# A change to a kernel

A Trainium2 kernel in Tile for eight cores. Each change is traced through the code before it is run; then its result is given, and at the end why.

## The inputs

From the reference program:

~~~python
kernel_name = 'mk_xattn_ffn_d1_seqx_r8_21a750'
~~~

The reference program's inputs, by name, type and shape, before any split over the cores:

~~~text
x: bfloat16 [16, 128, 256]
ctx_2048: bfloat16 [16, 128, 256]
L0_xattn_Wq: bfloat16 [256, 256]
L0_xattn_Wk: bfloat16 [64, 256]
L0_xattn_Wv: bfloat16 [64, 256]
L0_xattn_Wfc: bfloat16 [256, 256]
L0_xattn_bfc: bfloat16 [256]
L0_ffn_w_router: bfloat16 [256, 16]
L0_ffn_we1: bfloat16 [16, 256, 128]
L0_ffn_we3: bfloat16 [16, 256, 128]
L0_ffn_we2: bfloat16 [16, 128, 256]
L0_ffn_ws1: bfloat16 [256, 512]
L0_ffn_ws3: bfloat16 [256, 512]
L0_ffn_ws2: bfloat16 [512, 256]
~~~

## The kernel

This version passes the check below.

~~~python
from contextlib import ExitStack
from concourse import bass, libnrt, mybir
BF = mybir.dt.bfloat16
F32 = mybir.dt.float32
ACT = mybir.ActivationFunctionType
ALU = mybir.AluOpType
AX = mybir.AxisListType
ENG = mybir.EngineType
CORES = ("core_a", "core_b", "hbm")
D = 256
E = 16
SHIFT = 32.0
def input_shard_spec():
    return {
        "x": (CORES, None, None),
        "ctx_2048": (CORES, None, None),
    }
def kernel(tc, ins, outs):
    nc = tc.nc
    out = outs[0]
    with (
        tc.sbuf_pool(name="const", bufs=1) as cp,
        tc.sbuf_pool(name="work", bufs=2) as wp,
        tc.psum_pool(name="sm", bufs=2) as psm,
        tc.psum_pool(name="avp", bufs=1) as pav,
        tc.psum_pool(name="flp", bufs=1) as pfl,
        ExitStack() as late,
    ):
        early = ExitStack()
        pbig = early.enter_context(tc.psum_pool(name="big", bufs=2))
        ph = []
        def ctile(shape, dt, name):
            return cp.tile(shape, dt, name=name)
        xt = ctile([128, 2, D], BF, "xt")
        ct = ctile([128, 2, D], BF, "ct")
        wq = ctile([128, 2, D], BF, "wq")
        wk = ctile([64, D], BF, "wk")
        wv = ctile([64, D], BF, "wv")
        wfc = ctile([128, 2, D], BF, "wfc")
        bfc = ctile([128, D], BF, "bfc")
        wr = ctile([128, 2, E], BF, "wr")
        we1 = ctile([128, E, 2, 128], BF, "we1")
        we3 = ctile([128, E, 2, 128], BF, "we3")
        we2 = ctile([128, E, D], BF, "we2")
        ws1 = ctile([128, 2, 512], BF, "ws1")
        ws3 = ctile([128, 2, 512], BF, "ws3")
        ws2 = ctile([128, 4, D], BF, "ws2")
        nc.sync.dma_start(out=xt[:, 0], in_=ins["x"][0])
        nc.scalar.dma_start(out=ct[:], in_=ins["ctx_2048"][:].rearrange("b p d -> p b d"))
        nc.sync.dma_start(out=wk[:], in_=ins["L0_xattn_Wk"][:])
        nc.sync.dma_start(out=wq[:], in_=ins["L0_xattn_Wq"][:].rearrange("(t p) d -> p t d", p=128))
        nc.sync.dma_start(out=xt[:, 1], in_=ins["x"][1])
        nc.sync.dma_start(out=wv[:], in_=ins["L0_xattn_Wv"][:])
        ident = ctile([128, 128], BF, "ident")
        mk4 = ctile([128, 4, 4], F32, "mk4")
        mask = ctile([128, 4], F32, "mask")
        shift = ctile([128, 1], F32, "shift")
        nhalf = ctile([128, 1], F32, "nhalf")
        dummy = ctile([1, 1], F32, "dummy")
        vaug = ctile([128, 2, 8, 9], BF, "vaug")
        def dma_weights():
            nc.sync.dma_start(out=wfc[:], in_=ins["L0_xattn_Wfc"][:].rearrange("(t p) d -> p t d", p=128))
            nc.sync.dma_start(out=bfc[:], in_=ins["L0_xattn_bfc"][:].unsqueeze(0).broadcast_to([128, D]))
            nc.sync.dma_start(out=wr[:], in_=ins["L0_ffn_w_router"][:].rearrange("(p t) e -> p t e", t=2))
            nc.sync.dma_start(out=ws1[:], in_=ins["L0_ffn_ws1"][:].rearrange("(p t) h -> p t h", t=2))
            nc.sync.dma_start(out=ws3[:], in_=ins["L0_ffn_ws3"][:].rearrange("(p t) h -> p t h", t=2))
            nc.sync.dma_start(out=ws2[:], in_=ins["L0_ffn_ws2"][:].rearrange("(t p) d -> p t d", p=128))
            for q in range(4):
                es = slice(4 * q, 4 * q + 4)
                nc.sync.dma_start(out=we1[:, es], in_=ins["L0_ffn_we1"][es].rearrange("e (p t) h -> p e t h", t=2))
                nc.sync.dma_start(out=we3[:, es], in_=ins["L0_ffn_we3"][es].rearrange("e (p t) h -> p e t h", t=2))
                nc.sync.dma_start(out=we2[:, es], in_=ins["L0_ffn_we2"][es].rearrange("e p d -> p e d"))
        dma_weights()
        def w(shape, dt, tag, bufs=2):
            return wp.tile(shape, dt, name=tag, tag=tag, bufs=bufs)
        def sm(shape, dt, name):
            return psm.tile(shape, dt, name=name, tag="sm")
        def avt(shape, dt, name):
            return pav.tile(shape, dt, name=name, tag="av")
        zt = ctile([128, 512], BF, "zt")
        scr = []
        def fill(n, cols=128):
            if not scr:
                scr.append(pfl.tile([128, 512], F32, name="fill", tag="fill"))
            for _ in range(n):
                nc.tensor.matmul(scr[0][:, 0:cols], lhsT=zt[:, 0:128], rhs=zt[:, 0:cols], start=True, stop=True)
        def bn(src):
            st = w([128, 6], F32, "st")
            nc.vector.bn_stats(st[:], src)
            return st
        def aggr(st):
            mv = w([128, 2], F32, "mv")
            nc.vector.bn_aggr(mv[:], st[:])
            return mv
        def rstd(mv):
            rs = w([128, 1], F32, "rs")
            nc.vector.tensor_scalar_add(rs[:], mv[:, 1:2], 1e-5)
            nc.gpsimd.tensor_tensor(out=rs[:], in0=rs[:], in1=nhalf[:], op=ALU.pow)
            return rs
        def sub_mean(src, mv):
            xc = w([128, D], BF, "xc")
            nc.vector.tensor_scalar(out=xc[:], in0=src, scalar1=mv[:, 0:1], scalar2=None, op0=ALU.subtract)
            return xc
        def center(src, st):
            mv = aggr(st)
            rs = rstd(mv)
            return sub_mean(src, mv), rs
        def diag(rs):
            dg = w([128, 128], BF, "dg")
            nc.vector.tensor_scalar(out=dg[:], in0=ident[:], scalar1=rs[:], scalar2=None, op0=ALU.mult)
            return dg
        def flat(t):
            return t[:].rearrange("p a b -> p (a b)")
        ctT = ctile([128, 2, 2, 128], BF, "ctT")
        wkT = ctile([128, 2, 8, 4, 8], BF, "wkT")
        wvT = ctile([128, 2, 64], BF, "wvT")
        wqT = ctile([128, 2, 2, 128], BF, "wqT")
        wfcT = ctile([128, 2, 2, 128], BF, "wfcT")
        kTm = ctile([128, 2, 2, 4, 128], BF, "kTm")
        qT = ctile([128, 2, 2, 128], BF, "qT")
        mask_b = mask[:].unsqueeze(2).broadcast_to([128, 4, 128])
        def ctx_T(b):
            ps = sm([128, 2, 128], BF, "ctps") if b == 0 else avt([128, 2, 128], BF, "ctps")
            for kt in range(2):
                nc.tensor.transpose(ps[:, kt], ct[:, b, kt * 128:(kt + 1) * 128], ident[:])
            nc.scalar.copy(ctT[:, b], ps[:])
        def wk_T():
            ps = sm([128, 2, 64], BF, "wkps")
            for kt in range(2):
                nc.tensor.transpose(ps[:, kt], wk[:, kt * 128:(kt + 1) * 128], ident[0:64, 0:64])
            for kt in range(2):
                nc.vector.tensor_copy(wkT[:, kt], ps[:, kt].rearrange("p (g d) -> p g d", d=8)
                                      .unsqueeze(2).broadcast_to([128, 8, 4, 8]))
        def wv_T():
            ps = sm([128, 2, 64], BF, "wvps")
            for kt in range(2):
                nc.tensor.transpose(ps[:, kt], wv[:, kt * 128:(kt + 1) * 128], ident[0:64, 0:64])
            nc.vector.tensor_copy(wvT[:], ps[:])
        wqps = {}
        def wq_T(ft):
            ps = pbig.tile([128, 2, 128], BF, name="wqps", tag="big")
            for kt in range(2):
                nc.tensor.transpose(ps[:, kt], wq[:, ft, kt * 128:(kt + 1) * 128], ident[:])
            wqps[ft] = ps
        def wq_copy(ft):
            nc.scalar.copy(wqT[:, ft], wqps[ft][:])
        def wfc_T():
            scr.clear()
            ps = pfl.tile([128, 4, 128], BF, name="wfps", tag="fill")
            for i in range(4):
                nc.tensor.transpose(ps[:, i], wfc[:, i % 2, (i // 2) * 128:(i // 2 + 1) * 128], ident[:])
            nc.vector.tensor_copy(wfcT[:].rearrange("p a b c -> p (a b c)"), flat(ps))
        def v_proj(b):
            ps = sm([128, 64], F32, "vps")
            for kt in range(2):
                nc.tensor.matmul(ps[:], lhsT=ctT[:, b, kt], rhs=wvT[:, kt], start=kt == 0, stop=kt == 1)
            nc.vector.tensor_copy(vaug[:, b, :, 0:8], ps[:].rearrange("p (g d) -> p g d", d=8))
        def k_mm(ps, b, gs):
            for kt in range(2):
                nc.tensor.matmul(ps, lhsT=wkT[:, kt, gs * 4:(gs + 1) * 4].rearrange("p g r d -> p (g r d)"),
                                 rhs=ctT[:, b, kt], start=kt == 0, stop=kt == 1)
        kps0 = {}
        def k_proj0(gs):
            kps0[gs] = (avt if gs == 0 else sm)([128, 128], F32, "kps")
            k_mm(kps0[gs][:], 0, gs)
        def k_mask_dve(gs):
            nc.vector.tensor_tensor(out=kTm[:, 0, gs], in0=kps0[gs][:].unsqueeze(1).broadcast_to([128, 4, 128]),
                                    in1=mask_b, op=ALU.mult)
        def k_mask_act(gs, hh):
            nc.scalar.activation(out=kTm[:, 0, gs, hh], in_=kps0[gs][:], func=ACT.Copy, scale=mask[:, hh:hh + 1])
        def k_proj1():
            ps = avt([128, 2, 128], F32, "kps1")
            for gs in range(2):
                k_mm(ps[:, gs], 1, gs)
            kt1 = w([128, 2, 128], BF, "kt1", bufs=1)
            nc.vector.tensor_copy(kt1[:], ps[:])
            for gs in range(2):
                nc.gpsimd.tensor_tensor(out=kTm[:, 1, gs], in0=kt1[:, gs].unsqueeze(1).broadcast_to([128, 4, 128]),
                                        in1=mask_b, op=ALU.mult)
        xnTs = {}
        def xn_T(b, xc, dg):
            ps = sm([128, 2, 128], F32, "xnps")
            for kt in range(2):
                nc.tensor.matmul(ps[:, kt], lhsT=xc[:, kt * 128:(kt + 1) * 128], rhs=dg[:], start=True, stop=True)
            xnT = w([128, 2, 128], BF, "xnT")
            nc.vector.tensor_copy(xnT[:], ps[:])
            xnTs[b] = xnT
        def q_mm(ps, b, gs):
            for kt in range(2):
                nc.tensor.matmul(ps, lhsT=wqT[:, gs, kt], rhs=xnTs[b][:, kt], start=kt == 0, stop=kt == 1)
        def q_proj0(gs):
            ps = sm([128, 128], F32, "qps")
            q_mm(ps[:], 0, gs)
            nc.vector.tensor_copy(qT[:, 0, gs], ps[:])
        def q_proj1():
            ps = sm([128, 2, 128], F32, "qps1")
            for gs in range(2):
                q_mm(ps[:, gs], 1, gs)
            nc.vector.tensor_copy(qT[:, 1], ps[:])
        exs = {}
        avs = {}
        def scores(b, c):
            gs, gp = divmod(c, 2)
            sc = pbig.tile([128, 2, 4, 128], F32, name="sc", tag="big")
            for hh in range(4):
                for j in range(2):
                    r = 32 * (gp * 2 + j)
                    nc.tensor.matmul(sc[:, j, hh], lhsT=kTm[r:r + 32, b, gs, hh], rhs=qT[r:r + 32, b, gs],
                                     start=True, stop=True)
            ex = w([128, 8, 128], BF, "ex", bufs=8)
            nc.scalar.activation(out=flat(ex), in_=sc[:].rearrange("p a b c -> p (a b c)"), func=ACT.Exp,
                                 scale=8 ** -0.5, bias=shift[:])
            exs[b, c] = ex
        def av(b, c):
            if c == 0:
                avs[b] = [avt([128, 16, 9], F32, "av")]
            if c == 2:
                avs[b].append(sm([128, 16, 9], F32, "avB"))
            t, h0 = avs[b][c // 2], 8 * (c % 2)
            for j in range(2):
                for hh in range(4):
                    nc.tensor.matmul(t[:, h0 + j * 4 + hh], lhsT=exs[b, c][:, j * 4 + hh],
                                     rhs=vaug[:, b, c * 2 + j], start=True, stop=True)
        oTs = {}
        def attn_rec(b, part):
            nc.vector.reciprocal(recs[:, b, 16 * part:16 * part + 16], avs[b][part][:, :, 8])
        def attn_out(b, part):
            o = w([128, 16, 8], BF, f"o{part}")
            rec = recs[:, b, 16 * part:16 * part + 16]
            nc.vector.tensor_tensor(out=o[:], in0=avs[b][part][:, :, 0:8],
                                    in1=rec.unsqueeze(2).broadcast_to([128, 16, 8]), op=ALU.mult)
            os_[b, part] = o
        os_ = {}
        recs = ctile([128, 2, 32], F32, "recs")
        clamped = ctile([128, 2, 32], F32, "clamped")
        fine = ctile([128, 1], F32, "fine")
        onec = ctile([128, 1], F32, "onec")
        flag = ctile([1, 1], mybir.dt.int32, "flag")
        def guard_a():
            nc.gpsimd.tensor_scalar(out=clamped[:], in0=recs[:], scalar1=1e-25, scalar2=1e30, op0=ALU.max, op1=ALU.min)
        def guard_b():
            nc.vector.scalar_tensor_tensor(out=clamped[:], in0=clamped[:], scalar=1.0, in1=recs[:], op0=ALU.mult,
                                           op1=ALU.is_equal, accum_out=fine[:])
        def guard_c():
            ps = pfl.tile([1, 1], F32, name="flps", tag="fill")
            nc.tensor.matmul(ps[:], lhsT=fine[:], rhs=onec[:], start=True, stop=True)
            nc.vector.tensor_scalar(out=flag[:], in0=ps[:], scalar1=8192.0, scalar2=None, op0=ALU.not_equal)
        ops_ = {}
        def attn_T(b, gs):
            ops_[b] = sm([128, 128], BF, "ops")
            nc.tensor.transpose(ops_[b][:], os_[b, gs][:].rearrange("p a b -> p (a b)"), ident[:])
        def oT_copy(b, gs):
            oTs[b, gs] = w([128, 128], BF, f"oT{gs}")
            nc.vector.tensor_copy(oTs[b, gs][:], ops_[b][:])
        xTs, cws, fpss = {}, {}, {}
        xs = [ctile([128, D], F32, f"x1{b}") for b in range(2)]
        def fc_pre(b):
            fps = sm([128, D], F32, "fps")
            nc.tensor.matmul(fps[:], lhsT=ident[:], rhs=xt[:, b], start=True, stop=False)
            nc.tensor.matmul(fps[:], lhsT=ident[:], rhs=bfc[:], start=False, stop=False)
            fpss[b] = fps
        def fc(b, kt):
            nc.tensor.matmul(fpss[b][:], lhsT=oTs[b, kt][:], rhs=wfcT[:, kt].rearrange("p a b -> p (a b)"),
                             start=False, stop=kt == 1)
        def x1_copy(b):
            (nc.vector.tensor_copy if b == 0 else nc.scalar.copy)(xs[b][:], fpss[b][:])
        x2ps_ = {}
        def x2_T(b, xc, dg):
            ps = sm([128, 2, 128], F32, "x2ps")
            for kt in range(2):
                nc.tensor.matmul(ps[:, kt], lhsT=xc[:].rearrange("p (k t) -> p k t", t=2)[:, :, kt], rhs=dg[:],
                                 start=True, stop=True)
            x2ps_[b] = ps
        def xT_copy(b):
            xT = w([128, 2, 128], BF, "xT")
            nc.vector.tensor_copy(xT[:], x2ps_[b][:])
            xTs[b] = xT
        rt = {}
        lpss = {}
        def router_mm(b):
            lps = pfl.tile([128, E], F32, name="lps", tag="fill")
            for kt in range(2):
                nc.tensor.matmul(lps[:], lhsT=xTs[b][:, kt], rhs=wr[:, kt], start=kt == 0, stop=kt == 1)
            lpss[b] = lps
        def r_max(b):
            m8 = w([128, 8], F32, "m8")
            nc.vector.max(m8[:], lpss[b][:])
            rt[b, "m8"] = m8
        def r_th(b):
            nhm = w([128, 1], F32, "nhm")
            nc.vector.tensor_scalar_mul(nhm[:], rt[b, "m8"][:, 0:1], -0.5)
            th = w([128, E], F32, "th")
            nc.scalar.activation(out=th[:], in_=lpss[b][:], func=ACT.Tanh, scale=0.5, bias=nhm[:])
            nc.vector.memset(rt[b, "m8"][:, 4:8], 3e38)
            rt[b, "th"] = th
        def r_mr(b):
            mr = w([128, E], F32, "mr")
            nc.vector.match_replace(mr[:], rt[b, "m8"][:], lpss[b][:], -3e38)
            rt[b, "mr"] = mr
        def r_den(b):
            den = w([128, E], F32, "den")
            nc.vector.tensor_scalar(out=den[:], in0=rt[b, "th"][:], scalar1=-1.0, scalar2=1.0, op0=ALU.mult, op1=ALU.add)
            rt[b, "den"] = den
        def r_rcp(b):
            den = rt[b, "den"]
            nc.vector.reciprocal(den[:], den[:])
        def r_ew(b):
            ew = w([128, E], F32, "ew")
            nc.vector.scalar_tensor_tensor(out=ew[:], in0=rt[b, "th"][:], scalar=1.0, in1=rt[b, "den"][:], op0=ALU.add,
                                           op1=ALU.mult)
            rt[b, "ew"] = ew
        def r_es(b):
            es = w([128, E], F32, "es")
            ssum = w([128, 1], F32, "ssum")
            nc.vector.scalar_tensor_tensor(out=es[:], in0=rt[b, "mr"][:], scalar=-3e38, in1=rt[b, "ew"][:],
                                           op0=ALU.is_equal, op1=ALU.mult, accum_out=ssum[:])
            rt[b, "es"] = es, ssum
        def r_sr(b):
            ssum = rt[b, "es"][1]
            nc.vector.reciprocal(ssum[:], ssum[:])
        def r_cw(b):
            es, ssum = rt[b, "es"]
            cw = w([128, E], BF, "cw")
            nc.vector.tensor_scalar(out=cw[:], in0=es[:], scalar1=ssum[:], scalar2=0.8, op0=ALU.mult, op1=ALU.mult)
            cws[b] = cw
        def cw_bcast(b):
            ps = pfl.tile([E, 128], BF, name="cwps", tag="fill")
            nc.tensor.transpose(ps[:], cws[b][:], ident[:])
            cwps_[b] = ps
        cwps_ = {}
        def cw_send(b):
            ps = cwps_[b]
            cwT = w([E, 128], BF, "cwT")
            nc.scalar.copy(cwT[:], ps[:])
            dr = tc.dram_tile([E, 128], BF, name=f"cwd{b}")
            nc.sync.dma_start(out=dr[:], in_=cwT[:])
            cb = w([128, E, 128], BF, "cb")
            nc.sync.dma_start(out=cb[:], in_=dr[:].unsqueeze(0).broadcast_to([128, E, 128]))
            cbs[b] = cb
        gts, yps_, cbs = {}, {}, {}
        ys = [ctile([128, D], BF, f"y{b}") for b in range(2)]
        order = [(b, q) for b in range(2) for q in range(-1, 4)]
        sls = {}
        hps = {}
        def Hmm(i, v):
            b, q = order[i]
            hp = ph[0].tile([128, 4, 128], F32, name="hp", tag="hp")
            for u in range(4):
                for kt in range(2):
                    lw = (ws1, ws3)[v][:, kt, u * 128:(u + 1) * 128] if q < 0 else (we1, we3)[v][:, 4 * q + u, kt]
                    nc.tensor.matmul(hp[:, u], lhsT=lw, rhs=xTs[b][:, kt], start=kt == 0, stop=kt == 1)
            hps[i, v] = hp
        def Ha(i, v):
            b, q = order[i]
            t = w([128, 512], BF, ("sl", "h3")[v], bufs=4)
            nc.scalar.activation(out=t[:], in_=flat(hps[i, v]), func=(ACT.Silu, ACT.Copy)[v],
                                 scale=0.2 if v and q < 0 else 1.0)
            sls[i, v] = t
        def H(i):
            for v in range(2):
                Hmm(i, v)
                Ha(i, v)
        def G(i):
            sl, h3 = sls[i, 0], sls[i, 1]
            g1 = w([128, 4, 128], BF, "g1", bufs=10)
            nc.vector.tensor_tensor(out=flat(g1), in0=h3[:], in1=sl[:], op=ALU.mult)
            gts[i] = g1
        def M(i):
            b, q = order[i]
            g = w([128, 4, 128], BF, "g", bufs=8)
            nc.vector.tensor_tensor(out=g[:], in0=gts[i][:], in1=cbs[b][:, 4 * q:4 * q + 4], op=ALU.mult)
            gts[i] = g
        def O(i):
            b, q = order[i]
            first, last = q < 0, q == 3
            if first and b not in yps_:
                yps_[b] = (avt, sm)[b]([128, D], F32, "yps")
            for u in range(4):
                rw = ws2[:, u] if q < 0 else we2[:, 4 * q + u]
                nc.tensor.matmul(yps_[b][:], lhsT=gts[i][:, u], rhs=rw, start=first and u == 0,
                                 stop=last and u == 3)
        def Y(b):
            nc.vector.tensor_tensor(out=ys[b][:], in0=yps_[b][:], in1=xs[b][:], op=ALU.add)
        def attn_max(b):
            t = pfl.tile([128, 32, 9], F32, name="avm", tag="fill")
            avs[b] = [t[:, 0:16], t[:, 16:32]]
            for g in range(8):
                gs, r = g // 4, 32 * (g % 4)
                sc = sm([128, 4, 128], F32, "scm")
                nc.tensor.matmul(flat(sc), lhsT=qT[r:r + 32, b, gs], rhs=kTm[r:r + 32, b, gs].rearrange("p h k -> p (h k)"),
                                 start=True, stop=True)
                mx = w([128, 4], F32, "mx")
                nc.vector.tensor_reduce(out=mx[:], in_=sc[:], axis=AX.X, op=ALU.max)
                df = w([128, 4, 128], F32, "df")
                nc.vector.tensor_tensor(out=df[:], in0=sc[:], in1=mx[:].unsqueeze(2).broadcast_to([128, 4, 128]),
                                        op=ALU.subtract)
                exm = w([128, 4, 128], BF, "exm")
                nc.scalar.activation(out=flat(exm), in_=flat(df), func=ACT.Exp, scale=8 ** -0.5)
                pt = ph[0].tile([128, 4, 128], BF, name="pt", tag="hp")
                for hh in range(4):
                    nc.tensor.transpose(pt[:, hh], exm[:, hh], ident[:])
                exT = w([128, 4, 128], BF, "exT")
                nc.vector.tensor_copy(exT[:], pt[:])
                for hh in range(4):
                    nc.tensor.matmul(t[:, g * 4 + hh], lhsT=exT[:, hh], rhs=vaug[:, b, g], start=True, stop=True)
        def redo(b):
            attn_max(b)
            for gs in range(2):
                attn_rec(b, gs)
                attn_out(b, gs)
                attn_T(b, gs)
                oT_copy(b, gs)
            fc_pre(b)
            fc(b, 0)
            fc(b, 1)
            mv = w([128, 2], F32, "mv")
            nc.vector.bn_aggr(mv[:], bn(fpss[b][:])[:])
            rs = w([128, 1], F32, "rs")
            nc.vector.tensor_scalar_add(rs[:], mv[:, 1:2], 1e-5)
            nc.scalar.activation(out=rs[:], in_=rs[:], func=ACT.Sqrt)
            nc.vector.reciprocal(rs[:], rs[:])
            xc = w([128, D], BF, "xc")
            nc.vector.tensor_scalar(out=xc[:], in0=fpss[b][:], scalar1=mv[:, 0:1], scalar2=None, op0=ALU.subtract)
            x1_copy(b)
            x2_T(b, xc, diag(rs))
            xT_copy(b)
            router_mm(b)
            for f in (r_max, r_th, r_mr, r_den, r_rcp, r_ew, r_es, r_sr, r_cw):
                f(b)
            cb = w([128, E, 128], BF, "cb")
            for j in range(4):
                ps = sm([128, 4, 128], F32, "cbps")
                for u in range(4):
                    e = 4 * j + u
                    nc.tensor.matmul(ps[:, u], lhsT=cws[b][:, e:e + 1].broadcast_to([128, 128]), rhs=ident[:],
                                     start=True, stop=True)
                nc.scalar.copy(cb[:, 4 * j:4 * j + 4], ps[:])
            cbs[b] = cb
            for i in range(5 * b, 5 * b + 5):
                H(i)
                G(i)
                if order[i][1] >= 0:
                    M(i)
                O(i)
            Y(b)
        with tc.manual_schedule(engines={ENG.PE, ENG.Activation, ENG.DVE, ENG.Pool}):
            nc.gpsimd.memset(ident[:], 0.0)
            nc.gpsimd.affine_select(out=ident[:], in_=ident[:], compare_op=ALU.not_equal, fill=1.0,
                                    base=0, pattern=[[-1, 128]], channel_multiplier=1)
            nc.gpsimd.memset(mk4[:], 1.0)
            nc.gpsimd.affine_select(out=mk4[:], in_=mk4[:], compare_op=ALU.is_ge, fill=0.0,
                                    base=0, pattern=[[-32, 4], [-8, 4]], channel_multiplier=1)
            nc.gpsimd.affine_select(out=mk4[:], in_=mk4[:], compare_op=ALU.is_ge, fill=0.0,
                                    base=7, pattern=[[32, 4], [8, 4]], channel_multiplier=-1)
            nc.vector.memset(dummy[:], 0.0)
            nc.vector.memset(zt[:], 0.0)
            fill(5, 512)
            fill(1)
            nc.scalar.activation(out=dummy[:], in_=dummy[:], func=ACT.Exp)
            nc.vector.memset(nhalf[:], -0.5)
            nc.vector.memset(shift[:], -SHIFT)
            nc.gpsimd.memset(onec[:], 1.0)
            nc.vector.memset(vaug[:], 1.0)
            nc.vector.tensor_reduce(out=mask[:], in_=mk4[:].rearrange("p g h -> p h g"), axis=AX.X, op=ALU.add)
            xc0, rs0 = center(xt[:, 0], bn(xt[:, 0]))
            ctx_T(0)
            wk_T()
            fill(4)
            dg0 = diag(rs0)
            k_proj0(0)
            fill(1)
            st1 = bn(xt[:, 1])
            xn_T(0, xc0, dg0)
            wq_T(0)
            wq_T(1)
            k_proj0(1)
            fill(2)
            k_mask_act(0, 0)
            k_mask_act(0, 1)
            wq_copy(0)
            k_mask_act(0, 2)
            k_mask_act(0, 3)
            q_proj0(0)
            wq_copy(1)
            k_mask_dve(1)
            fill(2)
            ctx_T(1)
            scores(0, 0)
            q_proj0(1)
            xc1, rs1 = center(xt[:, 1], st1)
            scores(0, 1)
            wv_T()
            k_proj1()
            fill(8)
            v_proj(0)
            dg1 = diag(rs1)
            scores(0, 2)
            fill(3)
            xn_T(1, xc1, dg1)
            v_proj(1)
            wfc_T()
            scores(0, 3)
            q_proj1()
            av(0, 0)
            av(0, 1)
            attn_rec(0, 0)
            attn_out(0, 0)
            av(0, 2)
            scores(1, 0)
            av(0, 3)
            attn_rec(0, 1)
            attn_T(0, 0)
            oT_copy(0, 0)
            attn_out(0, 1)
            scores(1, 1)
            fill(2)
            fc_pre(0)
            attn_T(0, 1)
            oT_copy(0, 1)
            scores(1, 2)
            fc(0, 0)
            fc(0, 1)
            st = bn(fpss[0][:])
            mv = aggr(st)
            rs = rstd(mv)
            xc = sub_mean(fpss[0][:], mv)
            x1_copy(0)
            fill(4)
            av(1, 0)
            scores(1, 3)
            av(1, 1)
            nc.scalar.activation(out=dummy[:], in_=dummy[:], func=ACT.Silu)
            fill(9)
            dg = diag(rs)
            x2_T(0, xc, dg)
            xT_copy(0)
            attn_rec(1, 0)
            av(1, 2)
            fill(2)
            router_mm(0)
            r_max(0)
            attn_out(1, 0)
            r_th(0)
            early.close()
            ph.append(late.enter_context(tc.psum_pool(name="hpool", bufs=4)))
            Hmm(0, 0)
            Ha(0, 0)
            av(1, 3)
            r_mr(0)
            attn_rec(1, 1)
            Hmm(0, 1)
            Ha(0, 1)
            attn_T(1, 0)
            r_den(0)
            attn_out(1, 1)
            r_rcp(0)
            oT_copy(1, 0)
            r_ew(0)
            Hmm(1, 0)
            Ha(1, 0)
            attn_T(1, 1)
            fc_pre(1)
            r_es(0)
            oT_copy(1, 1)
            r_sr(0)
            r_cw(0)
            Hmm(1, 1)
            fc(1, 0)
            fc(1, 1)
            cw_bcast(0)
            cw_send(0)
            Ha(1, 1)
            st = bn(fpss[1][:])
            G(0)
            H(2)
            mv = aggr(st)
            rs = rstd(mv)
            xc = sub_mean(fpss[1][:], mv)
            x1_copy(1)
            G(1)
            O(0)
            H(3)
            guard_a()
            dg = diag(rs)
            x2_T(1, xc, dg)
            xT_copy(1)
            G(2)
            Hmm(4, 0)
            Ha(4, 0)
            router_mm(1)
            r_max(1)
            r_th(1)
            r_mr(1)
            Hmm(4, 1)
            Ha(4, 1)
            r_den(1)
            r_rcp(1)
            r_ew(1)
            r_es(1)
            r_sr(1)
            r_cw(1)
            H(5)
            G(3)
            G(4)
            guard_b()
            Hmm(6, 0)
            Ha(6, 0)
            cw_bcast(1)
            cw_send(1)
            Hmm(6, 1)
            Ha(6, 1)
            G(5)
            M(1)
            O(5)
            guard_c()
            O(1)
            H(7)
            G(6)
            M(2)
            O(2)
            H(8)
            G(7)
            M(3)
            O(3)
            M(4)
            H(9)
            O(4)
            G(8)
            M(6)
            M(7)
            O(6)
            M(8)
            O(7)
            G(9)
            M(9)
            O(8)
            O(9)
            rv = nc.values_load(flag[0:1, 0:1], engines=[ENG.PE, ENG.Activation, ENG.DVE], min_val=0, max_val=1)
            with tc.If(rv == 0) as cond:
                Y(0)
                Y(1)
            with cond.Else():
                for b in range(2):
                    redo(b)
        everys = [ctile([128, 8, D], BF, f"every{b}") for b in range(2)]
        ov = out[:].rearrange("(r b) p d -> b p r d", b=2)
        with tc.collective(replica_groups=[list(range(8))], shared_outs=[everys[0][:], everys[1][:]], sems=2) as cc:
            for b in range(2):
                for arm in tc.SwitchCoreId([ENG.Pool, ENG.SP], n=128):
                    me = arm.logical % 8
                    base = arm.logical - me
                    phys = [libnrt.logical_to_physical_core_id(base + r, arm.node_id_4, trn_type="TRN2")
                            for r in range(8)]
                    masks = [libnrt.get_dma_mask_from_physical(p, phys[0]) for p in phys]
                    if me == 0:
                        cc.wait_entry_barrier(synchronizes=[everys[b][:]])
                        cc.wait_inc(cc.sems[b], sum(bin(m).count("1") for m in masks[1:]), acquire=[everys[b][:]])
                        nc.sync.dma_start(out=ov[b][:, 1:8], in_=everys[b][:, 1:8])
                        nc.sync.dma_start(out=ov[b][:, 0], in_=ys[b][:])
                    else:
                        dst = libnrt.PhysicalAddress.from_phys(phys[0], node_id=arm.node_id_4)
                        cc.remote_dma(everys[b][:, me], ys[b][:], remote_sem=cc.sems[b], pid=dst.pnc,
                                      routing_id=dst.rid, dma_engine_mask=masks[me])
~~~

## The check

Each version is built for the chip and then run in the instruction-level simulator with its race detector on. The run must end, and the outputs must be finite and agree with the reference within bounds. A version can fail by a data race, a semaphore race, a deadlock, NaN or inf, wrong values, a read of memory that it has not written, or a refusal by the build. The simulator fills memory that was never written with NaN and refuses most reads of bytes that still belong to an earlier tile. Tile gives a tile its slot at its first write; tiles of one tag take their slots in the order in which the code first writes them, while other ready work may be reordered; a deadlock over slots is found when the kernel is built.

## Change 1, to the kernel above

~~~diff
--- before.py
+++ after.py
@@ -29,6 +29,7 @@
         early = ExitStack()
         pbig = early.enter_context(tc.psum_pool(name="big", bufs=2))
         ph = []
+        redoing = []
         def ctile(shape, dt, name):
             return cp.tile(shape, dt, name=name)
         xt = ctile([128, 2, D], BF, "xt")
@@ -74,6 +75,8 @@
         def w(shape, dt, tag, bufs=2):
             return wp.tile(shape, dt, name=tag, tag=tag, bufs=bufs)
         def sm(shape, dt, name):
+            if redoing:
+                return ph[0].tile(shape, dt, name=name, tag="hp")
             return psm.tile(shape, dt, name=name, tag="sm")
         def avt(shape, dt, name):
             return pav.tile(shape, dt, name=name, tag="av")
@@ -404,6 +407,7 @@
                 for hh in range(4):
                     nc.tensor.matmul(t[:, g * 4 + hh], lhsT=exT[:, hh], rhs=vaug[:, b, g], start=True, stop=True)
         def redo(b):
+            redoing.append(b)
             attn_max(b)
             for gs in range(2):
                 attn_rec(b, gs)
@@ -443,6 +447,7 @@
                     M(i)
                 O(i)
             Y(b)
+            redoing.clear()
         with tc.manual_schedule(engines={ENG.PE, ENG.Activation, ENG.DVE, ENG.Pool}):
             nc.gpsimd.memset(ident[:], 0.0)
             nc.gpsimd.affine_select(out=ident[:], in_=ident[:], compare_op=ALU.not_equal, fill=1.0,
@@ -621,12 +626,17 @@
             H(8)
             G(7)
             M(3)
+            M(4)
+            rv = nc.values_load(flag[0:1, 0:1], engines=[ENG.PE, ENG.Activation, ENG.DVE], min_val=0, max_val=1)
             O(3)
-            M(4)
-            H(9)
             O(4)
             G(8)
             M(6)
+            with tc.If(rv == 0) as cond:
+                Y(0)
+            with cond.Else():
+                redo(0)
+            H(9)
             M(7)
             O(6)
             M(8)
@@ -635,13 +645,10 @@
             M(9)
             O(8)
             O(9)
-            rv = nc.values_load(flag[0:1, 0:1], engines=[ENG.PE, ENG.Activation, ENG.DVE], min_val=0, max_val=1)
             with tc.If(rv == 0) as cond:
-                Y(0)
                 Y(1)
             with cond.Else():
-                for b in range(2):
-                    redo(b)
+                redo(1)
         everys = [ctile([128, 8, D], BF, f"every{b}") for b in range(2)]
         ov = out[:].rearrange("(r b) p d -> b p r d", b=2)
         with tc.collective(replica_groups=[list(range(8))], shared_outs=[everys[0][:], everys[1][:]], sems=2) as cc:
~~~

### Trace

1. Hunks in order.
 - `redoing = []`: a Python list, no memory.
 - `sm()`: while `redoing` is non-empty, tiles come from `ph[0]`, tag `hp` (4 PSUM slots), not tag `sm` (2 slots).
 - `redo(b)`: appends at the start, clears after `Y(b)`.
 - Schedule: `M(4)` and `values_load` move before `O(3)`. An `If` with `Y(0)` / `redo(0)` follows `M(6)`, and `H(9)` now follows that `If`.
 - Tail: the last `If` keeps only `Y(1)` / `redo(1)`, reusing `rv`.

2. Is `flag` written before the moved load? `guard_c()` stands before `O(1)`; it runs a matmul into `flps`, then DVE writes `flag[:]`. Every new position lies after it, and `guard_b` needs `recs` of both b, whose last `attn_rec(1, 1)` is far earlier. Tile tracks the read of `flag`, so this load is ordered.

3. Is `yps_[0]` complete at `Y(0)`? Its terms are O(0), O(1), O(2), O(3), O(4). The new order is `M(3) M(4) values_load O(3) O(4) G(8) M(6) If`, so all five precede; `O(4)` carries stop through q == 3. `xs[0]` was written by `x1_copy(0)`. `M(4)` reads `gts[4]` from `G(4)` and `cbs[0]`, both earlier. Complete.

4. PSUM capacity: sm 2 + av 1 + fill 1 + hp 4 = 8 banks, unchanged. The largest redirected tile is `[128,4,128]` F32, 2 KiB, one bank; `fps` is 1 KiB.

5. Can the hp tag run out inside `redo(0)`? On entry, `H(8)` has issued both `Ha(8)` reads, and `H(9)` has allocated nothing.
 - attn_max, g=0: `scm`, then `pt`. `scm` ends at the DVE subtract before `pt` is filled; `pt` ends at the `exT` copy. g=3 and g=7 repeat this, at most two live.
 - Then `ops` twice, each read by `oT_copy`.
 - `fps` lives through `x1_copy`; `x2ps` follows.
 - Four `cbps`, each copied by ACT at once; then two `hp` per H, each read by its `Ha`.
 No step needs five live tiles, so no slot cycle appears. `yps_[1]` keeps its `sm` slot untouched.

6. Fill tag, one slot: `flps` was read into `flag`; `avm` takes the slot, its last reads are the two `attn_out` calls, and `lps` comes after them. `cwps` of b=1 was copied by `cw_send(1)` earlier.

7. Does `redo(0)` take over SBUF tiles that b=1 still needs? This is the real danger, since previously no b=1 work followed it.
 - `xT`, 2 slots: tiles for b=0 and b=1. The redo tile is the third; b=0's last reader was Hmm(4), so its slot is free. `H(9)` still reads b=1's.
 - `cb`, 2 slots: the redo one needs b=0's, whose last reader `M(4)` now precedes the `If`. b=1's stays for M(7) to M(9).
 - `g1`, 10 slots: G(0..8) made nine; live are 7 and 8. Redo makes five and `G(9)` one more: six, for the eight slots that are not live. No clash.
 - `g`, 8 slots: M(1), M(2), M(3), M(4), M(6) fill 0–4, with slot 4 (i=6) live until `O(6)`. Redo M(1..4) take 5, 6, 7, 0; M(7), M(8), M(9) take 1, 2, 3.
 - `sl`/`h3`, 4 slots: G(8) has consumed index 8 already; nothing is live.

8. Do the Python dictionaries mislead later code? Redo overwrites keys with b=0 or i in 0..4. Later calls use `xTs[1]`, `gts[6..9]`, `cbs[1]`, `yps_[1]`, `xs[1]`. No key is shared.

9. Accumulation: the b=1 group is open from `O(5)` across the `If`. The PSUM page of the Trainium skill says a first-matmul flag clears bits over its own 2 KiB bank only; redo writes the hp, fill and av banks, so `yps_[1]` keeps its bits. Redo's O(0) restarts `yps_[0]` with start=True, discarding the old sum.

10. Engines: redo uses PE, ACT and DVE only, exactly those given to `values_load`. `rstd` with its gpsimd pow is not called there. `rv` is not rewritten between the two conditions. ACT functions change inside the branch, with Silu and Copy after it; the ScalarE page says the back end places a load before each activation needing one.

11. In `redo(1)`, `redoing` was cleared and is filled again; all ten H are done, so hp is free. `yps_[1]` exists, so `O(5)` allocates nothing. `ys[0]` and `ys[1]` are each written on either branch before the collective's tracked read.

12. Weighing: no fault found. Riskiest is the hp/`cb` reuse by a branch in mid-stream with b=1 work following; `M(4)` before the `If`, and `H(8)` consumed before it, close that. What remains is slot bookkeeping across the join, which Tile owns. The forecast is a pass.

Verdict before the run: it passes the check (chance of passing: 82 in 100).

### Result

The version passed the check.

## Why change 1 passed

A near version deadlocked:

~~~text
concourse.bass_interp.DeadlockException: Deadlock detected!
Tile scm_910 (needed by I-907, BassTileConditionalBlock from kernel.py::630) is waiting for a slot of tag 'sm' of pool 'sm' (bufs=2); only 1 of that tag's slots is held (by yps_813), but this control-flow block can't start until as many are free as its body uses.
If the tiles on a line above must be live at the same time, raise bufs= for their tag or give some of them another tag.
Core 0, ins I-1297, InstMatmult from kernel.py::351 deadlocked waiting for instruction I-907, BassTileConditionalBlock from kernel.py::630 to start in instruction I-1297
[cut]
~~~

From that version to this one:

~~~diff
--- before.py
+++ after.py
@@ -30,4 +30,5 @@
         pbig = early.enter_context(tc.psum_pool(name="big", bufs=2))
         ph = []
+        redoing = []
         def ctile(shape, dt, name):
             return cp.tile(shape, dt, name=name)
@@ -75,4 +76,6 @@
             return wp.tile(shape, dt, name=tag, tag=tag, bufs=bufs)
         def sm(shape, dt, name):
+            if redoing:
+                return ph[0].tile(shape, dt, name=name, tag="hp")
             return psm.tile(shape, dt, name=name, tag="sm")
         def avt(shape, dt, name):
@@ -405,4 +408,5 @@
                     nc.tensor.matmul(t[:, g * 4 + hh], lhsT=exT[:, hh], rhs=vaug[:, b, g], start=True, stop=True)
         def redo(b):
+            redoing.append(b)
             attn_max(b)
             for gs in range(2):
@@ -444,4 +448,5 @@
                 O(i)
             Y(b)
+            redoing.clear()
         with tc.manual_schedule(engines={ENG.PE, ENG.Activation, ENG.DVE, ENG.Pool}):
             nc.gpsimd.memset(ident[:], 0.0)
~~~

The most fragile place is the start of the first conditional block, whose `redo(0)` body runs while the b=1 accumulation is open. `O(5)` has already given `yps_[1]` one of the two `sm` slots, and it is not released until `Y(1)`, after the block.

The message supplies the deciding rule here, as it puts it for tag `sm`: this control-flow block can't start until as many of that tag's slots are free as its body uses. In the near version the body takes `scm` and later tiles from `sm`. The message names `scm_910`, one slot held by `yps_813`, and a matmult, I-1297, waiting for block I-907 to start. I-1297 is likely a b=1 matmul after the block.

Here `redoing.append(b)` makes `sm()` return `ph[0].tile(shape, dt, name=name, tag="hp")`, so the body needs no `sm` slot. Its four `hp` slots can all be free: `Ha(8)` reads the last ones and `H(9)` comes after the block. `redoing.clear()` ends the diversion.

In the original kernel `redo` also used `sm`, but `Y(1)` stood inside the only block, after `O(9)`. Nothing after the block needed `yps_[1]`; that this is what protected it is likely, not printed.

On a chip. No chip run of this version is shown, and a pass in the simulator leaves that open.

The trace in hindsight. The forecast was right. Step 5 decided it: `H(9)` had allocated nothing, and "`yps_[1]` keeps its `sm` slot untouched". It counted tiles live at once and never stated the block-start rule of the message, but its entry state satisfies that rule: all four `hp` slots can be free. Step 7's recount also meets it: `g1` holds two of ten for a body of five, `g` one of eight for four, `sl`/`h3` none of four. No step's finding is false; only step 7's aside that no b=1 work followed `redo(0)` before overlooks `redo(1)`, which came next in the old loop but rebuilt its own work tiles. The pass settles the slot doubt of step 12 for the build. It does not show that the simulated inputs took the `redo` arm, so the pass is no evidence for the values on that arm.

To carry over. When a conditional block is moved into the middle of an open accumulation, count for each pool tag the slots its body uses against those still held at entry by tiles whose last use comes after the block.
